# A change to a kernel

A Trainium2 kernel in raw Bass. Each change is traced through the code before it is run; then its result is given, and at the end why.

## The inputs

From the reference program:

~~~python
kernel_name = 'mk_gnn_resnorm_d4_gnn_r32_eda0b3'
~~~

The reference program's inputs, by name, type and shape:

~~~text
x: float32 [3125, 64]
src: int32 [100000]
dst: int32 [100000]
edge_attr_16: float32 [100000, 16]
edge_attr_64: float32 [100000, 64]
edge_attr_9: float32 [100000, 9]
edge_type_64: int32 [100000]
edge_weight1: float32 [100000, 1]
L0_gnn_W_l: float32 [64, 64]
L0_gnn_b_l: float32 [64]
L0_gnn_W_r: float32 [64, 64]
L0_gnn_b_r: float32 [64]
L0_gnn_W_e: float32 [16, 64]
L0_gnn_att: float32 [4, 16]
L0_gnn_bias: float32 [64]
L0_gnn_gamma: float32 [64]
L0_gnn_beta: float32 [64]
L1_gnn_Wq: float32 [64, 128]
L1_gnn_Cqk: float32 [64, 9, 128]
L1_gnn_Cv: float32 [64, 9, 128]
L1_gnn_k_w1: float32 [64, 64]
L1_gnn_k_b1: float32 [64]
L1_gnn_k_w2: float32 [64, 128]
L1_gnn_k_b2: float32 [128]
L1_gnn_v_w1: float32 [64, 64]
L1_gnn_v_b1: float32 [64]
L1_gnn_v_w2: float32 [64, 128]
L1_gnn_v_b2: float32 [128]
L1_gnn_W_out: float32 [128, 64]
L1_gnn_W_self: float32 [64, 64]
L1_gnn_gamma: float32 [64]
L1_gnn_beta: float32 [64]
L2_gnn_Wq: float32 [64, 64]
L2_gnn_bq: float32 [64]
L2_gnn_Wk: float32 [64, 64]
L2_gnn_bk: float32 [64]
L2_gnn_Wv: float32 [64, 64]
L2_gnn_bv: float32 [64]
L2_gnn_Wo: float32 [64, 64]
L2_gnn_bo: float32 [64]
L2_gnn_Wf: float32 [64, 64]
L2_gnn_bf: float32 [64]
L2_gnn_gamma: float32 [64]
L2_gnn_beta: float32 [64]
L3_gnn_basis: float32 [64, 64, 64]
L3_gnn_comp: float32 [64, 64]
L3_gnn_bias: float32 [64]
L3_gnn_res_w: float32 [64, 64]
L3_gnn_res_b: float32 [64]
L3_gnn_gamma: float32 [64]
L3_gnn_beta: float32 [64]
~~~

## The kernel

This version passes the check below. Parts that the changes do not touch are left out, as marked.

~~~python
import concourse.bass as bass
from concourse import mybir
from contextlib import ExitStack
F32 = mybir.dt.float32
# ... lines 5 to 10 stand in the diff
NODES, EDGES, D = 3125, 100000, 64
P = 128
K = 25
NP = NODES // K
NPAD = P * K
C = 8
J = 784
NCH = J // C
EPAD = P * J
# ... lines 20 to 22 left out
HEADS = [4, 8, 4, 4]
SUMS = [68, 136, 68, 64]
# ... lines 25 to 30 stand in the diff
for _n, _w in (("W_l", 64), ("W_r", 64), ("Wq1", 128), ("W_self", 64), ("k_w1", 64), ("v_w1", 64), ("Wk", 64),
               ("Wv", 64), ("Wq2", 64), ("Wf", 64), ("Wo", 64), ("res_w", 64), ("comp", 64)):
    W_COLS[_n] = (_at, _at + _w)
    _at += _w
W_ALL = _at
V_NAMES = ["b_l", "b_r", "zero_q0", "zero_q1", "zero_s", "bk", "bv", "bq", "bf", "att", "bias0", "gamma0", "beta0",
# ... lines 37 to 43 stand in the diff
        scratch[name] = nc.dram_tensor(name, shape, dt, kind="Internal").ap()
        return scratch[name]
    xl_tab, xr_tab = dram("xl_tab", [NPAD, 64]), dram("xr_tab", [NPAD, 64])
    x1_tab, q1_tab = dram("x1_tab", [NPAD, 128]), dram("q1_tab", [NPAD, 128])
    kv_tab, q2_tab = dram("kv_tab", [NPAD, 128]), dram("q2_tab", [NPAD, 64])
    rel_tab = dram("rel_tab", [NPAD * RELS, 64])
    scan_tabs = [dram(f"scan{l}", [EPAD, ROW[l]]) for l in range(4)]
    carry_tabs = [dram(f"carry{l}", [NPAD, ROW[l]]) for l in range(4)]
    relidx = dram("relidx", [P, J], I32)
    spread = dram("spread", [EPAD, 64])
# ... lines 54 to 60 left out
    with top:
        def sb(name, shape, dt=F32, ctx=top):
            return ctx.enter_context(nc.sbuf_tensor(unique(name), shape, dt))
# ... lines 64 to 67 left out
        WO_T = sb("WO_T", [P, 64])
        RESW_T = sb("RESW_T", [64, 64])
        COMP_T = sb("COMP_T", [64, 64])
        IDENT = sb("IDENT", [P, P])
# ... lines 72 to 75 left out
        END_AT = sb("END_AT", [P, K], I32)
        START_AT = sb("START_AT", [P, K], I32)
        FIRST_DST = sb("FIRST_DST", [P, 1], I32)
        CARRY_AT = sb("CARRY_AT", [P, 1], I32)
        PASS = sb("PASS", [P, 1])
        SC = [sb(f"SC{b}", [P, max(ROW), 1 + C]) for b in range(2)]
        parked = top.enter_context(nc.semaphore("parked"))
# ... lines 83 to 87 left out
        def phase_semaphore(name):
            sem = nc.alloc_semaphore(unique(name))
# ... lines 90 to 97 left out
        class Steps:
            def __init__(self, eng, sem, base=0):
# ... lines 100 to 104 left out
            def wait(self, back=0):
                self.eng.wait_ge(self.sem, self.base + (self.n - back))
# ... lines 107 to 109 left out
        def chunks(eng, step, peeled=2):
            for t in range(peeled):
                step(t, t // 2, t % 2, t == 0, False)
            with eng.Fori(peeled // 2, NCH // 2 - 1) as n:
                step(n * 2, n, 0, False, False)
                step(n * 2 + 1, n, 1, False, False)
            step(NCH - 2, NCH // 2 - 1, 0, False, False)
            step(NCH - 1, NCH // 2 - 1, 1, False, True)
        def all_chunks(step):
            for t in range(NCH):
                step(t, t // 2, t % 2, t == 0, t == NCH - 1)
        def wait(eng, sem, value):
            if not isinstance(value, int) or value > 0:
                eng.wait_ge(sem, value)
                if eng is nc.sync and not isinstance(value, int):
                    eng.sem_inc(parked, 1)
# ... lines 126 to 141 left out
        with ExitStack() as ctx:
            def s(name):
                return phase_semaphore(name)
# ... lines 145 to 152 left out
            AT_SEG = sb("AT_SEG", [P, KT], I32, ctx)
# ... lines 154 to 165 left out
            with nc.Block() as block:
# ... lines 167 to 198 left out
                def _(pool):
# ... lines 200 to 203 left out
                    nc.gpsimd.affine_select(out=IDENT[:, :], in_=IDENT[:, :], compare_op=ALU.not_equal, fill=1.0,
                                            base=0, pattern=[[-1, P]], channel_multiplier=1).then_inc(consts, 1)
                    nc.gpsimd.memset(ZERO[:, :], 0.0).then_inc(zeroed, 1)
                    for l in range(4):
                        at = sum(ROW[:l])
                        nc.gpsimd.memset(NULL[:, at:at + SUMS[l]], 0.0).then_inc(nulled, 1)
                        nc.gpsimd.memset(NULL[:, at + SUMS[l]:at + ROW[l]], NEG).then_inc(nulled, 1)
                    for part, (k0, k1) in enumerate(PARTS):
                        pool.wait_ge(seg_known, min(part, len(SEARCH) - 1) + 1)
                        for k in range(k0, k1):
                            pool.indirect_dma_start(
                                out=GS[:, k, :], out_offset=None, in_=segments,
                                in_offset=bass.IndirectOffsetOnAxis(ap=AT_SEG[:, k:k + 1], axis=0),
# ... lines 217 to 277 left out
                def _(pe):
                    pe.wait_ge(diagonal, 1)
                    nc.tensor.matmul(FB[:, 0:SEGS], ONES[:, :], FD[:, :, :].rearrange("p q c -> p (q c)"),
                                     start=True, stop=True).then_inc(firsts_out, 1)
# ... lines 282 to 288 stand in the diff
                def s(name):
                    return phase_semaphore(name)
                XT = sb("XT", [64, NPAD], F32, ctx)
                TAB = sb("TAB", [P, K, n_out], F32, ctx)
                doubles = [tab for tab, at, _ in tables if at is None]
# ... lines 294 to 298 left out
                if relations is not None:
                    whi_all, wlo_all = relations
# ... lines 301 to 306 stand in the diff
                with nc.Block() as block:
                    @block.tensor
                    def _(pe):
                        for g, (k0, m) in enumerate(GROUPS):
                            if g >= 2:
                                pe.wait_ge(t_copied, g - 1)
                            for c in range(m):
                                last = nc.tensor.transpose(PT[g % 2][0:64, c * P:(c + 1) * P], X[:, k0 + c, :],
                                                           IDENT[:, :])
                            last.then_inc(t_done, 1)
                        for u, (k0, m) in enumerate(units):
                            pe.wait_ge(t_copied, min((k0 + m - 1) // 4 + 1, len(GROUPS)))
                            if u >= 4:
                                pe.wait_ge(m_copied, u - 3)
# ... lines 321 to 336 left out
                    def _(act):
                        for g, (k0, m) in enumerate(GROUPS):
# ... lines 339 to 346 stand in the diff
                                  .then_inc(rel_hi, 1)
                    @block.vector
                    def _(v):
                        if doubles:
                            nc.vector.tensor_copy(XD[:, :, :], X[:, :, :].rearrange("p k f -> p (k f)").unsqueeze(2)
                                                  .to_broadcast([P, K * D, 2])).then_inc(doubled, 1)
                        for u, (k0, m) in enumerate(units):
                            v.wait_ge(m_done, u + 1)
                            nc.vector.tensor_tensor(
                                TAB[:, k0:k0 + m, :],
                                PO[u % 4][:, 0:m * n_out].rearrange("p (k n) -> p k n", k=m),
                                biases.unsqueeze(1).to_broadcast([P, m, n_out]), ALU.add).then_inc(m_copied, 1)
                        if keep is not None:
# ... lines 360 to 367 stand in the diff
                                                        whi_all[:, :, 8 * g:8 * g + 8].bitcast(F32),
# ... lines 369 to 374 stand in the diff
                                pool.wait_ge(m_copied, k // per + 1)
                                pool.indirect_dma_start(
                                    out=spread_tab, in_=TAB[:, k, spread_at:spread_at + width], in_offset=None,
                                    out_offset=bass.IndirectOffsetOnAxis(ap=START_AT[:, k:k + 1], axis=0),
                                    bounds_check=EPAD - 1, oob_is_err=False).then_inc(scattered, 16)
                            pool.wait_ge(scattered, 16 * K)
                    @block.sync
                    def _(sp):
# ... lines 383 to 386 left out
                        if relations is not None:
                            for a in range(2):
                                sp.dma_start(BASIS[:, 64 * a:64 * a + 64, :], basis).then_inc(basis_in, 16)
                        made = [(tab, at, width) for tab, at, width in tables if at is not None]
                        k0 = 0
                        for ready in (len(units) // 2, len(units)):
                            sp.wait_ge(m_copied, ready)
                            k1 = min(ready * per, K)
                            for tab, at, width in made:
                                sp.dma_start(tab.rearrange("(p k) f -> p k f", k=K)[:, k0:k1, :],
                                             TAB[:, k0:k1, at:at + width]).then_inc(stored, 16)
# ... lines 398 to 400 left out
        def project_relations(WHI, WLO):
            with ExitStack() as ctx:
                def s(name):
                    return phase_semaphore(name)
# ... lines 405 to 418 left out
                with nc.Block() as block:
# ... lines 420 to 486 left out
                    def _(v):
                        def split(g):
# ... lines 489 to 491 left out
                            nc.vector.tensor_tensor(lo, PT[g % 2][64:128, 0:m * P], lo.bitcast(F32),
                                                    ALU.subtract).then_inc(t_split, 1)
# ... lines 494 to 506 left out
                        for r in range(4):
                            m = min(8 * r + 8, K) - 8 * r
                            v.wait_ge(res_done, r + 1)
                            nc.vector.tensor_tensor(
                                KEEP[:, 8 * r:8 * r + m, :], PT[r % 2][:, 0:m * 64].rearrange("p (k n) -> p k n", k=m),
                                vec("res_b").unsqueeze(1).to_broadcast([P, m, 64]), ALU.add).then_inc(res_copied, 1)
# ... lines 513 to 527 left out
        class Edges:
            def __init__(self, ctx, layer, tables, indices):
                self.layer, self.tables, self.indices = layer, tables, indices
                self.H, self.R = HEADS[layer], SUMS[layer]
                self.FE = self.H * CH
                self.weights = self.R > self.FE
# ... lines 534 to 540 stand in the diff
                self.G = [self.pair(f"G{g}", [P, C, w]) for g, (_, w, _) in enumerate(tables)]
# ... lines 542 to 567 left out
                self.rows_in = [[self.sem(f"rows{g}_in{b}") for b in range(2)] for g in range(len(tables))]
                self.ready, self.a_steps, self.b_steps = self.sem("ready"), self.sem("a_steps"), self.sem("b_steps")
                self.args_ready, self.exps_ready = self.sem("args_ready"), self.sem("exps_ready")
                self.decays_ready, self.scanned = self.sem("decays_ready"), self.sem("scanned")
# ... lines 572 to 591 left out
            def sem(self, name):
                return phase_semaphore(name)
            def pair(self, name, shape, dt=F32):
                return [sb(f"{name}{b}", shape, dt, self.ctx) for b in range(2)]
# ... lines 596 to 598 left out
            def bank(self, name):
                return self.ctx.enter_context(nc.psum_tensor(unique(name), [P, 512], F32))
# ... lines 601 to 611 left out
            def first_rows(self, pool, table):
                pool.indirect_dma_start(out=self.FIRST[:, :], out_offset=None, in_=table,
                                        in_offset=bass.IndirectOffsetOnAxis(ap=FIRST_DST[:, 0:1], axis=0))\
                    .then_inc(self.first_in, 16)
            def load_spread(self, sp, t, n, b, first):
                if not first:
                    wait(sp, self.raw_turned, t - 1)
                sp.dma_start(self.RAW[b][:, :, :], row_view(spread, t)).then_inc(self.raw_in[b], 16)
            def turn(self, act, t, n, b, first):
                wait(act, self.raw_in[b], (n + 1) * 16)
                if not first:
                    if self.layer == 0:
                        wait(act, self.expanded, t)
                        wait(act, self.scanned, t - 1)
# ... lines 626 to 632 left out
                nc.scalar.activation(self.XI[b][:, :, 1:1 + C], self.RAW[b][:, :, :].rearrange("p j f -> p f j"),
                                     ACT.Copy).then_inc(self.raw_turned, 1)
                if self.layer == 2:
                    self.same_factors(act, t, b, first)
                else:
                    nc.scalar.activation(self.HOLD[b][:, :, 1:1 + C],
                                         SAME[:, bass.ds(t * C, C)].unsqueeze(1).to_broadcast([P, 64, C]),
                                         ACT.Copy).then_inc(self.held, 1)
# ... lines 641 to 657 left out
            def gathers(self, pool):
                def step(t, n, b, first, last):
                    wait(pool, self.idx_in[b], (n + 1) * (16 * len(self.indices)))
                    if not first:
                        if self.layer == 0:
                            wait(pool, self.weighted, t - 1)
# ... lines 664 to 670 stand in the diff
                                in_offset=bass.IndirectOffsetOnAxis(ap=self.IDX[which][b][:, c:c + 1], axis=0),
                            ).then_inc(self.rows_in[g][b], 16)
                chunks(pool, step)
# ... lines 674 to 680 stand in the diff
            def maxima(self, v, st, t, n, b, first):
# ... lines 682 to 697 left out
            def sums(self, v, t, n, b, first, rows, weight=None):
# ... lines 699 to 703 left out
                if weight is None:
                    w = self.EX[b][:, 1, :, :].unsqueeze(2).to_broadcast([P, H, CH, C])
                    ins = nc.vector.tensor_tensor(
                        self.MSG[:, 0:FE, 1:1 + C].rearrange("p (h c) j -> p h c j", c=CH),
                        rows.rearrange("p j (h c) -> p h c j", c=CH), w, ALU.mult)
                    if self.layer == 0:
                        ins.then_inc(self.weighted, 1)
# ... lines 711 to 723 left out
                nc.vector.tensor_tensor_scan(flat(SC[b][:, 0:R, :]), flat(self.DEC[b][:, :, :]),
                                             flat(self.MSG[:, :, :]), 0.0, ALU.mult, ALU.add)\
                    .then_inc(self.scanned, 1)
                wait(v, self.scanned, t + 1)
# ... lines 728 to 785 left out
        def edges_0(src_ap):
            with ExitStack() as ctx:
# ... lines 788 to 808 left out
                with nc.Block() as block:
# ... lines 810 to 889 left out
                        def step(t, n, b, first, last):
                            if first:
                                wait(pe, we_in, 16)
                                project_attributes(0, 0, 0, True)
                                wait(pe, w_in, 16 * 4)
                                hide(0, 0, 0, True)
                                wait(pe, b2_in, 16 * 4)
                            weigh(t, b, 0, first)
                            if not last:
                                project_attributes(t + 1, n + b, 1 - b, False)
                                hide(t + 1, n + b, 1 - b, False)
                            weigh(t, b, 1, False)
# ... lines 902 to 921 left out
                        def step(t, n, b, first, last):
                            if first:
                                e.turn(act, 0, 0, 0, True)
                                wait(act, w_in, 16 * 4)
                                rectify(0, 0)
                            if not last:
                                e.turn(act, t + 1, n + b, 1 - b, False)
                            if not first:
                                take_weights(t - 1, before(n, b), 1 - b, 1)
                                e.store_rows(act, t - 1, before(n, b), 1 - b, t < 3)
                            e.factors(act, t, n, b, first)
                            if not last:
                                e.carry_maxima(act, t, b)
                                breaks(t + 1)
                            take_weights(t, n, b, 0)
                            if not last:
                                rectify(t + 1, 1 - b)
# ... lines 939 to 943 left out
                    def _(v):
# ... lines 945 to 960 left out
                        def logits(t, n, b, first):
# ... lines 962 to 964 left out
                            wait(v, e.rows_in[0][b], (n + 1) * (16 * C))
# ... lines 966 to 979 left out
                        def step(t, n, b, first, last):
                            if first:
                                e.expand(v, 0, 0, 0, True)
                                add_own(0, 0)
                            logits(t, n, b, first)
                            if not last:
                                e.expand(v, t + 1, n + b, 1 - b, False)
                            e.sums(v, t, n, b, first, e.G[0][b][:, :, :])
# ... lines 988 to 1093 stand in the diff
                            st.then(nc.vector.tensor_reduce(e.LG[:, :, 0:C].rearrange("p h j -> p j h"),
                                                            e.T1[:, :, :].rearrange("p j (h c) -> p j h c", c=CH),
                                                            AX.X, ALU.add))
                            if not first:
                                wait(v, e.exps_ready, t)
# ... lines 1099 to 1116 stand in the diff
                EW_IN = sb("EW_IN", [P, J], F32, ctx)
                EW = ctx.enter_context(nc.psum_tensor(unique("EW"), [P, 1024], F32))
                ew_in, ew_turned = e.sem("ew_in"), e.sem("ew_turned")
                with nc.Block() as block:
                    @block.sync
                    def _(sp):
                        def step(t, n, b, first, last):
                            e.load_indices(sp, t, n, b, first)
                            if first:
                                sp.dma_start(EW_IN[:, :], ew).then_inc(ew_in, 16)
# ... lines 1127 to 1133 left out
                        def step(t, n, b, first, last):
                            e.factors(act, t, n, b, first)
                            e.store_rows(act, t, n, b, first)
# ... lines 1137 to 1139 left out
                    def _(v):
# ... lines 1141 to 1147 left out
                        def step(t, n, b, first, last):
                            wait(v, e.rows_in[0][b], (n + 1) * (16 * C))
                            e.sums(v, t, n, b, first, e.G[0][b][:, :, :], EW[:, bass.ds(t * C, C)])
                        chunks(v, step)
        def edges_1(src_ap):
            with ExitStack() as ctx:
# ... lines 1154 to 1157 left out
                SRC = sb("SRC", [P, J], I32, ctx)
# ... lines 1159 to 1176 left out
                src_in, flagged, broken = e.sem("src_in"), e.sem("flagged"), e.sem("broken")
# ... lines 1178 to 1180 left out
                with nc.Block() as block:
# ... lines 1182 to 1187 left out
                        def step(t, n, b, first, last):
                            if not first:
                                wait(sp, made, t * 2 - 2)
                            if t == 1:
                                wait(sp, e.rows_in[0][0], 16 * C)
                            for h in range(2):
                                sp.dma_start(SHB[b][h:P:2, :, :].rearrange("p k n -> p (k n)"),
                                             ea9t[bass.ds(t, 1), h, 0:4 * C * P].to_broadcast([64, 4 * C * P]))\
                                  .then_inc(sh_in[b], 16)
                            if not first:
                                wait(sp, q_steps, (t - 1) * (C - 1) + 1)
                                wait(sp, asked, t - 1)
                            sp.dma_start(Q[b][:, :, :], row_view(spread_q, t)).then_inc(q_in[b], 16)
                            if not first:
                                wait(sp, made, t * 2 - 1)
                            sp.dma_start(SH_LAST[:, :], ea9t[bass.ds(t, 1), 0, 4 * C * P:5 * C * P]
                                         .to_broadcast([P, C * P])).then_inc(last_in, 16)
                            if not first:
                                wait(sp, col_used, t * 2 - 2)
                            sp.dma_start(WKV[b][:, :, :], row_view(wkv_tab, t)).then_inc(wkv_in[b], 16)
                        all_chunks(step)
                    @block.gpsimd
                    def _(pool):
                        pool.indirect_dma_start(out=FIRST_Q[:, :], out_offset=None, in_=q1_tab,
                                                in_offset=bass.IndirectOffsetOnAxis(ap=FIRST_DST[:, 0:1], axis=0))\
# ... lines 1213 to 1230 left out
                        def step(t, n, b, first, last):
                            wait(pool, turned, t - 1)
                            for col in range(C):
                                if col == 4:
                                    if t >= 4:
                                        messages(t - 4, n - 2, b)
                                    if t >= 1:
                                        low_part(t - 1, 1 - b)
                                at = t * C + col
                                pool.indirect_dma_start(
                                    out=e.G[0][b][:, col, :], out_offset=None, in_=x1_tab,
                                    in_offset=bass.IndirectOffsetOnAxis(ap=SRC[:, at:at + 1], axis=0),
                                ).then_inc(e.rows_in[0][b], 16)
# ... lines 1244 to 1276 left out
                        def step(t, n, b, first, last):
                            if first:
                                turn(0, 0, 0, True)
                            column(t, b, 0, first)
                            if not last:
                                turn(t + 1, n + b, 1 - b, False)
                            for c in range(1, C):
                                column(t, b, c, first)
# ... lines 1285 to 1321 left out
                        def step(t, n, b, first, last):
                            if not first:
                                e.factors(act, t - 1, before(n, b), 1 - b, isinstance(t, int) and t == 1)
                                e.carry_maxima(act, t - 1, 1 - b)
                            nc.scalar.activation(e.BR[:, :, 1:1 + C], BREAK[:, t * C:t * C + C].unsqueeze(1)
                                                 .to_broadcast([P, 8, C]), ACT.Copy).then_inc(broken, 1)
                            if t + 2 < NCH:
                                flags(t + 2)
                            if not last:
                                split_last(t + 1, 1 - b)
                            if t >= 2:
                                wait(act, rest_scanned, t - 1)
                                e.store_rows(act, t - 2, n - 1, b, t < 4)
                            if t >= 1:
                                decays(t - 1, 1 - b)
                                send_weights(t - 1, 1 - b)
# ... lines 1338 to 1478 left out
        def finish_layer(layer):
# ... lines 1480 to 1485 left out
            with ExitStack() as ctx:
                def s(name):
                    return phase_semaphore(name)
                def bank(name):
                    return ctx.enter_context(nc.psum_tensor(unique(name), [P, 512], F32))
# ... lines 1491 to 1512 left out
                MERGES = GROUPS if project_agg else GROUPS[0:5] + [(20, 5)]
# ... lines 1514 to 1531 left out
                with nc.Block() as block:
                    @block.gpsimd
                    def _(pool):
                        carry_at = 6 if layer == 1 else 4
                        for k in range(K):
                            if k == carry_at:
                                pool.wait_ge(carry_nulled[layer], 16 * NULL_PARTS[layer])
                                pool.wait_ge(c_row, groups)
                                pool.indirect_dma_start(
                                    out=tab, in_=CROW[:, :], in_offset=None,
                                    out_offset=bass.IndirectOffsetOnAxis(ap=CARRY_AT[:, 0:1], axis=0),
                                    bounds_check=NPAD - 1, oob_is_err=False).then_inc(carried, 16)
                            pool.indirect_dma_start(
                                out=GN[:, k, :], out_offset=None, in_=scan_tabs[layer],
                                in_offset=bass.IndirectOffsetOnAxis(ap=END_AT[:, k:k + 1], axis=0),
# ... lines 1547 to 1561 left out
                    def _(pe):
# ... lines 1563 to 1580 left out
                        for g, (k0, m) in enumerate(MERGES):
                            if project_agg:
                                weights = WO_T[:, :] if layer == 1 else wcol("Wo")
# ... lines 1584 to 1659 left out
                    def _(v):
# ... lines 1661 to 1795 left out
                        for g, (k0, m) in enumerate(MERGES):
# ... lines 1797 to 1800 left out
                            else:
                                v.wait_ge(rows_in[g], 16 * m)
# ... lines 1803 to 1848 left out
        project(wcol("Wq1", "W_self"), 192, vec("zero_q0", 3), [(q1_tab, 0, 128), (x1_tab, None, 128)], 128, 0,
                spread_q, 128)
        end_phase()
        edges_1(src)
        end_phase()
        finish_layer(1)
        end_phase()
# ... lines 1856 to 1865 stand in the diff
        project_relations(WHI, WLO)
        rel_weights.close()
# ... lines 1868 to 1875 left out
def kernel(**inputs):
# ... lines 1877 to 1881 left out
    def padded(v, rows):
        return np.concatenate([v, np.zeros((rows - v.shape[0],) + v.shape[1:], v.dtype)])
# ... lines 1884 to 1886 left out
    w64 = np.concatenate([a["L0_gnn_W_l"], a["L0_gnn_W_r"], a["L1_gnn_Wq"], a["L1_gnn_W_self"], a["L1_gnn_k_w1"],
                          a["L1_gnn_v_w1"], a["L2_gnn_Wk"], a["L2_gnn_Wv"], a["L2_gnn_Wq"], a["L2_gnn_Wf"],
                          a["L2_gnn_Wo"], a["L3_gnn_res_w"], a["L3_gnn_comp"]], axis=1)
    we8 = np.zeros((C, 16, C, D), f32)
    for c in range(C):
        we8[c, :, c, :] = a["L0_gnn_W_e"]
    w2 = np.zeros((P, 256), f32)
    w2[0:64, 0:128], w2[64:128, 128:256] = a["L1_gnn_k_w2"], a["L1_gnn_v_w2"]
    arrays = {
        "x": padded(a["x"], NPAD),
        "dst_shifted": np.concatenate([np.full(1, -1, np.int32), dst, np.full(EPAD - EDGES + J, NODES, np.int32)]),
        "src": padded(a["src"].astype(np.int32), EPAD).reshape(P, J),
        "ea16t": padded(a["edge_attr_16"], EPAD).reshape(P, NCH, C, 16).transpose(1, 2, 3, 0).reshape(NCH, P, P),
        "ea64t": padded(a["edge_attr_64"], EPAD).reshape(P, NCH, C // 2, 2, 64).transpose(1, 3, 4, 2, 0)
                 .reshape(NCH, P, 4 * P),
        "ea9t": padded(np.concatenate([a["edge_attr_9"], np.zeros((EDGES, 1), f32)], axis=1), EPAD)
# ... lines 1903 to 1908 stand in the diff
                .reshape(SH, 64, 256)),
        "w1": np.concatenate([np.concatenate([a["L1_gnn_k_w1"], a["L1_gnn_v_w1"]], axis=1)] * 2),
        "w2": w2,
        "b1": np.concatenate([a["L1_gnn_k_b1"], a["L1_gnn_v_b1"]]).reshape(P, 1),
        "b2": np.concatenate([a["L1_gnn_k_b2"], a["L1_gnn_v_b2"]]).reshape(1, 256),
        "wout": a["L1_gnn_W_out"],
        "vecs": np.concatenate([np.zeros(64, f32) if n is None else a[n].reshape(64) for n in _VECS])
                .reshape(1, V_ALL),
# ... lines 1917 to 1925 left out
    graph_kernel(nc, out=out, **args)
    r = run_bass_kernel_spmd(nc, [arrays], core_ids=[0])
    return r.results[0]["out"]
~~~

## The check

Each version is built for the chip and then run in the instruction-level simulator with its race detector on. The run must end, and the outputs must be finite and agree with the reference within bounds. A version can fail by a data race, a semaphore race, a deadlock, NaN or inf, wrong values, a read of memory that it has not written, or a refusal by the build. The simulator fills memory that was never written with NaN and refuses most reads of bytes that still belong to an earlier tile.

## Change 1, to the kernel above

~~~diff
--- before.py
+++ after.py
@@ -5,6 +5,7 @@
 I32 = mybir.dt.int32
 BF16 = mybir.dt.bfloat16
 F32R = mybir.dt.float32r
+U16 = mybir.dt.uint16
 ALU = mybir.AluOpType
 ACT = mybir.ActivationFunctionType
 AX = mybir.AxisListType
@@ -25,6 +26,14 @@
 ROW = [s + h for s, h in zip(SUMS, HEADS)]
 NEG = -1.0e30
 GROUPS = [(k, min(4, K - k)) for k in range(0, K, 4)]
+PICK_FROM = 2
+BATCHES = (NCH - PICK_FROM) // 3
+def picks(t):
+    return 0 if t < PICK_FROM else 2 if (t - PICK_FROM) % 3 == 2 else 1
+PICKED = [(t, c) for t in range(NCH) for c in range(C - picks(t), C)]
+PICK_AT = [sum(picks(q) for q in range(t)) for t in range(NCH)]
+ROWS_AT = [sum(C - picks(q) for q in range(t % 2, t + 1, 2)) for t in range(NCH)]
+assert len(PICKED) == 4 * BATCHES
 assert NP * K == NODES and NCH % 2 == 0 and EPAD >= EDGES
 W_COLS = {}
 _at = 0
@@ -37,7 +46,7 @@
            "gamma1", "beta1", "bo", "gamma2", "beta2", "bias3", "res_b", "gamma3", "beta3"]
 V_AT = {n: i * 64 for i, n in enumerate(V_NAMES)}
 V_ALL = 64 * len(V_NAMES)
-def graph_kernel(nc, x, dst_shifted, src, ea16t, ea64t, ea9t, etype, ew, w64, we8, cfix, w1, w2, b1, b2, wout, vecs, basis,
+def graph_kernel(nc, x, dst_shifted, src, ea16t, ea64t, ea9t, etype, ew, src4, w64, we8, cfix, w1, w2, b1, b2, wout, vecs, basis,
                  out):
     scratch = {}
     def dram(name, shape, dt=F32):
@@ -282,7 +291,7 @@
                     pe.wait_ge(loaded, 64)
                     nc.tensor.transpose(PR[0][0:64, 0:64], wcol("res_w"), IDENT[0:64, 0:64]).then_inc(tposed, 1)
                     nc.tensor.transpose(PR[1][0:64, 0:64], wcol("comp"), IDENT[0:64, 0:64]).then_inc(tposed, 1)
-        def project(weights, n_out, biases, tables, keep, spread_at=None, spread_tab=spread, width=64, relations=None):
+        def project(weights, n_out, biases, tables, keep, spread_at=None, spread_tab=spread, width=64, relations=None, pieces=None):
             per = 512 // n_out
             units = [(k, min(per, K - k)) for k in range(0, K, per)]
             with ExitStack() as ctx:
@@ -301,6 +310,12 @@
                     BASIS = sb("BASIS", [64, P, 64], F32, ctx)
                     PW = [ctx.enter_context(nc.psum_tensor(unique(f"PW{b}"), [P, 512], F32)) for b in range(2)]
                     basis_in, rel_w, rel_hi, rel_lo = s("basis_in"), s("rel_w"), s("rel_hi"), s("rel_lo")
+                if pieces is not None:
+                    KV3, NODE16 = pieces
+                    REST = sb("REST", [P, K, 128], F32, ctx)
+                    NODE = sb("NODE", [P, K], I32, ctx)
+                    numbered, kv_high, kv_rest, kv_middle, kv_low = (s("numbered"), s("kv_high"), s("kv_rest"),
+                                                                     s("kv_middle"), s("kv_low"))
                 scattered = s("scattered")
                 t_done, t_copied, m_done, m_copied, stored = (s("t_done"), s("t_copied"), s("m_done"),
                                                               s("m_copied"), s("stored"))
@@ -339,8 +354,14 @@
                             act.wait_ge(t_done, g + 1)
                             nc.scalar.activation(XT[:, k0 * P:(k0 + m) * P], PT[g % 2][0:64, 0:m * P], ACT.Copy)\
                               .then_inc(t_copied, 1)
+                        if pieces is not None:
+                            act.wait_ge(m_copied, len(units))
+                            nc.scalar.activation(KV3[:, :, 0, :], TAB[:, :, 0:128], ACT.Copy).then_inc(kv_high, 1)
                         if relations is not None:
                             for g in range(8):
+                                if pieces is not None and g == 1:
+                                    act.wait_ge(kv_rest, 1)
+                                    nc.scalar.activation(KV3[:, :, 1, :], REST[:, :, :], ACT.Copy).then_inc(kv_middle, 1)
                                 act.wait_ge(rel_w, g + 1)
                                 nc.scalar.activation(whi_all[:, :, 8 * g:8 * g + 8],
                                                      PW[g % 2][:, :].rearrange("i (o r) -> i r o", o=8), ACT.Copy)\
@@ -360,8 +381,19 @@
                             v.wait_ge(m_copied, len(units))
                             nc.vector.tensor_copy(KEEP[:, :, :], TAB[:, :, keep:keep + 64])\
                               .then_inc(m_copied, 1)
+                        if pieces is not None:
+                            v.wait_ge(numbered, 1)
+                            nc.vector.tensor_copy(NODE16[:, :, :], NODE[:, :].unsqueeze(2).to_broadcast([P, K, P]))\
+                              .then_inc(numbered, 1)
+                            v.wait_ge(kv_high, 1)
+                            nc.vector.tensor_tensor(REST[:, :, :], TAB[:, :, 0:128], KV3[:, :, 0, :], ALU.subtract)\
+                              .then_inc(kv_rest, 1)
                         if relations is not None:
                             for g in range(8):
+                                if pieces is not None and g == 2:
+                                    v.wait_ge(kv_middle, 1)
+                                    nc.vector.tensor_tensor(KV3[:, :, 2, :], REST[:, :, :], KV3[:, :, 1, :],
+                                                            ALU.subtract).then_inc(kv_low, 1)
                                 v.wait_ge(rel_hi, g + 1)
                                 nc.vector.tensor_tensor(wlo_all[:, :, 8 * g:8 * g + 8],
                                                         PW[g % 2][:, :].rearrange("i (o r) -> i r o", o=8),
@@ -369,6 +401,8 @@
                                                         ALU.subtract).then_inc(rel_lo, 1)
                     @block.gpsimd
                     def _(pool):
+                        if pieces is not None:
+                            nc.gpsimd.iota(NODE[:, :], [[1, K]], base=0, channel_multiplier=K).then_inc(numbered, 1)
                         if spread_at is not None:
                             pool.wait_ge(spread_zeroed, 16 * BLANKS)
                             for k in range(K):
@@ -534,7 +568,6 @@
                 self.running_max = layer < 2
                 self.ctx = ctx
                 self.N_READY = (10, 8, 7, 7)[layer]
-                self.gathered = C - 1 if layer == 2 else C
                 H, R = self.H, self.R
                 self.MS = [SC[b][:, R:R + H, :] for b in range(2)]
                 self.IDX = {n: self.pair(f"IDX_{n}", [P, C], I32) for n in indices}
@@ -664,7 +697,7 @@
                         else:
                             wait(pool, self.scanned, t - 1)
                     pool.sem_inc(parked, 1)
-                    for c in range(self.gathered):
+                    for c in range(C):
                         for g, (tab, _, which) in enumerate(self.tables):
                             pool.indirect_dma_start(
                                 out=self.G[g][b][:, c, :], out_offset=None, in_=tab,
@@ -674,7 +707,7 @@
             def load_indices(self, sp, t, n, b, first):
                 if not first:
                     for g in range(len(self.tables)):
-                        wait(sp, self.rows_in[g][b], n * (16 * self.gathered))
+                        wait(sp, self.rows_in[g][b], n * (16 * C))
                 for name, source in self.indices.items():
                     sp.dma_start(self.IDX[name][b][:, :], source[:, bass.ds(t * C, C)])\
                       .then_inc(self.idx_in[b], 16)
@@ -988,106 +1021,113 @@
                             if not last:
                                 add_own(t + 1, 1 - b)
                         chunks(v, step)
-        def edges_2(src_ap):
+        def edges_2(src_ap, src4_ap, KV3, NODE16):
             with ExitStack() as ctx:
-                e = Edges(ctx, 2, [(kv_tab, 128, "src")], {"src": src_ap})
+                e = Edges(ctx, 2, [(kv_tab, 128, "src")], {})
                 N = slice(0, NP)
                 SRC = sb("SRC", [P, J], I32, ctx)
-                SRC_F = sb("SRC_F", [P, NCH], F32, ctx)
-                NODE, NODE_F = sb("NODE", [P, K], I32, ctx), sb("NODE_F", [P, K], F32, ctx)
-                KV = sb("KV", [P, K, 128], F32, ctx)
-                HOT = sb("HOT", [P, K, P], F32, ctx)
-                SPREAD, PICK = e.bank("SPREAD"), e.bank("PICK")
-                src_in, kv_in, numbered, cast = e.sem("src_in"), e.sem("kv_in"), e.sem("numbered"), e.sem("cast")
-                src_spread, picked, placed = e.sem("src_spread"), e.sem("picked"), e.sem("placed")
-                hot = [e.sem("hot_low"), e.sem("hot_high")]
-                low_read = e.sem("low_read")
-                HALVES = (slice(0, 13), slice(13, K))
+                SRC4, ID16 = e.pair("SRC4", [P, 4 * P], I32), e.pair("ID16", [P, 4 * P], U16)
+                HOT = e.pair("HOT", [P, K, 4 * P], BF16)
+                TURNED = sb("TURNED", [P, 4 * P], F32, ctx)
+                PICK, BACK = e.bank("PICK"), e.bank("BACK")
+                src_in, narrowed, compared = e.sem("src_in"), e.sem("narrowed"), e.sem("compared")
+                src4_in = [e.sem(f"src4_in{b}") for b in range(2)]
+                picked, taken, turned_back, placed = e.sem("picked"), e.sem("taken"), e.sem("turned_back"), e.sem("placed")
                 with nc.Block() as block:
                     @block.sync
                     def _(sp):
+                        def load_sources(i):
+                            wait(sp, narrowed, i - 1)
+                            sp.dma_start(SRC4[i % 2][:, :], src4_ap[i:i + 1, :].to_broadcast([P, 4 * P]))\
+                              .then_inc(src4_in[i % 2], 16)
                         sp.dma_start(SRC[:, :], src_ap).then_inc(src_in, 16)
+                        load_sources(0)
+                        load_sources(1)
                         def step(t, n, b, first, last):
-                            e.load_indices(sp, t, n, b, first)
                             e.load_spread(sp, t, n, b, first)
-                            if first:
-                                sp.dma_start(KV[N, :, :], kv_tab[0:NODES, :].rearrange("(p k) f -> p k f", k=K))\
-                                  .then_inc(kv_in, 16)
+                            if t % 3 == 0 and t // 3 + 2 < BATCHES:
+                                load_sources(t // 3 + 2)
                         all_chunks(step)
                     @block.gpsimd
                     def _(pool):
-                        nc.gpsimd.iota(NODE[:, :], [[1, K]], base=0, channel_multiplier=K).then_inc(numbered, 1)
                         e.first_rows(pool, q2_tab)
-                        e.gathers(pool)
+                        wait(pool, src_in, 16)
+                        def step(t, n, b, first, last):
+                            wait(pool, e.scanned, t - 1)
+                            for c in range(C - picks(t)):
+                                pool.indirect_dma_start(
+                                    out=e.G[0][b][:, c, :], out_offset=None, in_=kv_tab,
+                                    in_offset=bass.IndirectOffsetOnAxis(ap=SRC[:, t * C + c:t * C + c + 1], axis=0),
+                                ).then_inc(e.rows_in[0][b], 16)
+                        all_chunks(step)
                     @block.tensor
                     def _(pe):
-                        wait(pe, cast, 2)
-                        wait(pe, kv_in, 16)
-                        def spread_sources(t):
-                            wait(pe, hot[1], t)
-                            nc.tensor.matmul(SPREAD[:, 0:P], SRC_F[:, t:t + 1].to_broadcast([P, P]), IDENT[:, :],
-                                             start=True, stop=True).then_inc(src_spread, 1)
-                        spread_sources(0)
-                        def step(t, n, b, first, last):
-                            wait(pe, hot[0], t + 1)
-                            wait(pe, placed, t)
-                            for k in range(0, 13):
-                                ins = nc.tensor.matmul(PICK[:, 0:128], HOT[N, k, :], KV[N, k, :], start=(k == 0),
-                                                       stop=False)
-                            ins.then_inc(low_read, 1)
-                            wait(pe, hot[1], t + 1)
-                            if not last:
-                                spread_sources(t + 1)
-                            for k in range(13, K):
-                                ins = nc.tensor.matmul(PICK[:, 0:128], HOT[N, k, :], KV[N, k, :], start=False,
-                                                       stop=(k == K - 1))
+                        for i in range(BATCHES):
+                            wait(pe, compared, 4 * i + 4)
+                            wait(pe, taken, i)
+                            for piece in range(3):
+                                for k in range(K):
+                                    ins = nc.tensor.matmul(PICK[:, :], KV3[N, k, piece, :], HOT[i % 2][N, k, :],
+                                                           start=(piece == 0 and k == 0), stop=(piece == 2 and k == K - 1))
                             ins.then_inc(picked, 1)
-                        all_chunks(step)
+                            wait(pe, taken, i + 1)
+                            wait(pe, placed, 3 * i)
+                            for q in range(4):
+                                ins = nc.tensor.transpose(BACK[:, q * P:(q + 1) * P], TURNED[:, q * P:(q + 1) * P],
+                                                          IDENT[:, :])
+                            ins.then_inc(turned_back, 1)
                     @block.scalar
                     def _(act):
+                        def narrow(i):
+                            wait(act, src4_in[i % 2], (i // 2 + 1) * 16)
+                            wait(act, compared, 4 * (i - 1))
+                            nc.scalar.activation(ID16[i % 2][:, :], SRC4[i % 2][:, :], ACT.Copy).then_inc(narrowed, 1)
+                        def take(i):
+                            wait(act, picked, i + 1)
+                            wait(act, turned_back, i)
+                            nc.scalar.activation(TURNED[:, :], PICK[:, :], ACT.Copy).then_inc(taken, 1)
+                        def place(t, b):
+                            at, m = PICK_AT[t] % 4, picks(t)
+                            wait(act, turned_back, PICK_AT[t] // 4 + 1)
+                            wait(act, e.scanned, t - 1)
+                            nc.scalar.activation(e.G[0][b][:, C - m:C, :],
+                                                 BACK[:, at * P:(at + m) * P].rearrange("p (c f) -> p c f", c=m),
+                                                 ACT.Copy).then_inc(placed, 1)
+                        narrow(0)
+                        narrow(1)
                         wait(act, e.ready, e.N_READY)
-                        def place(t, b):
-                            wait(act, picked, t + 1)
-                            wait(act, e.scanned, t - 1)
-                            nc.scalar.activation(e.G[0][b][:, C - 1, :], PICK[:, 0:128], ACT.Copy).then_inc(placed, 1)
                         def step(t, n, b, first, last):
                             if first:
                                 e.turn(act, t, n, b, True)
-                                place(0, 0)
                             e.factors(act, t, n, b, first)
                             if not last:
+                                if picks(t + 1) and PICK_AT[t + 1] % 4 == 0:
+                                    take(PICK_AT[t + 1] // 4)
                                 e.turn(act, t + 1, n + b, 1 - b, False)
-                                place(t + 1, 1 - b)
+                                if picks(t + 1):
+                                    place(t + 1, 1 - b)
                             e.store_rows(act, t, n, b, first)
+                            if t % 3 == 2 and t // 3 + 2 < BATCHES:
+                                narrow(t // 3 + 2)
                         all_chunks(step)
                         e.drain_stores(act)
                     @block.vector
                     def _(v):
+                        def compare(i, q):
+                            wait(v, narrowed, i + 1)
+                            wait(v, picked, i - 1)
+                            nc.vector.tensor_tensor(HOT[i % 2][N, :, q * P:(q + 1) * P],
+                                                    ID16[i % 2][N, q * P:(q + 1) * P].unsqueeze(1).to_broadcast([NP, K, P]),
+                                                    NODE16[N, :, :], ALU.is_equal).then_inc(compared, 1)
                         e.constants(nc.vector)
-                        wait(v, numbered, 1)
-                        nc.vector.tensor_copy(NODE_F[:, :], NODE[:, :]).then_inc(cast, 1)
-                        wait(v, src_in, 16)
-                        nc.vector.tensor_copy(SRC_F[:, :], SRC[:, :].rearrange("p (t c) -> p t c", c=C)[:, :, C - 1])\
-                          .then_inc(cast, 1)
-                        wait(v, cast, 2)
+                        for q in range(4):
+                            compare(0, q)
                         wait(v, e.ready, e.N_READY)
-                        def compare(t, half):
-                            ks = HALVES[half]
-                            m = ks.stop - ks.start
-                            if half == 0:
-                                wait(v, src_spread, t + 1)
-                                wait(v, low_read, t)
-                            else:
-                                wait(v, picked, t)
-                            nc.vector.tensor_tensor(HOT[N, ks, :], SPREAD[N, 0:P].unsqueeze(1).to_broadcast([NP, m, P]),
-                                                    NODE_F[N, ks].unsqueeze(2).to_broadcast([NP, m, P]), ALU.is_equal)\
-                              .then_inc(hot[half], 1)
-                        compare(0, 0)
-                        compare(0, 1)
                         def scores(t, n, b, first):
                             st = Steps(v, e.a_steps, t * 2)
-                            wait(v, e.rows_in[0][b], (n + 1) * (16 * e.gathered))
-                            wait(v, placed, t + 1)
+                            wait(v, e.rows_in[0][b], ROWS_AT[t] * 16)
+                            if picks(t):
+                                wait(v, placed, t - PICK_FROM + 1)
                             st.then(nc.vector.tensor_tensor(e.T1[:, :, :], e.G[0][b][:, :, 0:64],
                                                             e.XE[b][:, :, 1:1 + C].rearrange("p f j -> p j f"),
                                                             ALU.mult))
@@ -1099,18 +1139,19 @@
                             nc.vector.tensor_scalar(e.ARG[:, 1, :, :], e.LG[:, :, 0:C], -5.0 * D ** 0.5, 5.0 * D ** 0.5,
                                                     ALU.max, ALU.min).then_inc(e.args_ready, 1)
                         def step(t, n, b, first, last):
+                            if t < PICK_FROM:
+                                ahead = [(1, 2 * t), (1, 2 * t + 1)]
+                            else:
+                                i, r = divmod(t - PICK_FROM, 3)
+                                ahead = [(i + 2, q) for q in ((0, 1), (2,), (3,))[r] if i + 2 < BATCHES]
                             e.expand(v, t, n, b, first)
-                            more = not isinstance(t, int) or t + 2 < NCH
-                            if first:
-                                compare(1, 0)
-                                compare(1, 1)
                             scores(t, n, b, first)
-                            if more:
-                                compare(t + 2, 0)
+                            if ahead:
+                                compare(*ahead[0])
                             e.sums(v, t, n, b, first, e.G[0][b][:, :, 64:128])
-                            if more:
-                                compare(t + 2, 1)
-                        chunks(v, step)
+                            if ahead[1:]:
+                                compare(*ahead[1])
+                        all_chunks(step)
         def edges_3():
             with ExitStack() as ctx:
                 e = Edges(ctx, 3, [(rel_tab, 64, "rel")], {"rel": relidx})
@@ -1856,10 +1897,14 @@
         rel_weights = ExitStack()
         WHI = sb("WHI", [P, RELS, 64], F32R, rel_weights)
         WLO = sb("WLO", [P, RELS, 64], F32R, rel_weights)
+        layer_2 = ExitStack()
+        KV3 = sb("KV3", [P, K, 3, 128], BF16, layer_2)
+        NODE16 = sb("NODE16", [P, K, P], U16, layer_2)
         project(wcol("Wk", "Wf"), 256, vec("bk", 4), [(kv_tab, 0, 128), (q2_tab, 128, 64)], 192,
-                128, relations=(WHI, WLO))
+                128, relations=(WHI, WLO), pieces=(KV3, NODE16))
         end_phase()
-        edges_2(src)
+        edges_2(src, src4, KV3, NODE16)
+        layer_2.close()
         end_phase()
         finish_layer(2)
         end_phase()
@@ -1903,6 +1948,8 @@
                 .reshape(P, NCH, C, 5, 2).transpose(1, 4, 3, 2, 0).reshape(NCH, 2, 5 * C * P),
         "etype": padded(a["edge_type_64"].astype(np.int32), EPAD).reshape(P, J),
         "ew": padded(a["edge_weight1"], EPAD).reshape(P, J),
+        "src4": np.stack([padded(a["src"].astype(np.int32), EPAD).reshape(P, J)[:, t * C + c] for t, c in PICKED])
+                .reshape(BATCHES, 4 * P),
         "w64": w64,
         "we8": we8.reshape(P, C * D),
         "cfix": paired(np.concatenate([a["L1_gnn_Cqk"].transpose(1, 0, 2), a["L1_gnn_Cv"].transpose(1, 0, 2)], axis=2)
~~~

### Trace

1. The diff in order.
 - Constants: U16, `PICK_FROM = 2`, `BATCHES`, `picks`, `PICKED`, `PICK_AT`, `ROWS_AT`; a new input `src4`.
 - `project`: `pieces` adds REST, NODE and semaphores `numbered`, `kv_high`, `kv_rest`, `kv_middle`, `kv_low`. ScalarE, VectorE and GpSimd gain instructions on KV3 and NODE16.
 - `Edges`: `gathered` goes, and the loops use C.
 - `edges_2`: indices become `{}`; SRC_F, NODE_F, KV and SPREAD go; SRC4, ID16, HOT (bf16 pair), TURNED and BACK come. All five engine programs change, and VectorE moves from `chunks` to `all_chunks`.
 - Call site: the `layer_2` stack holds KV3 and NODE16. Host: the `src4` array.

2. Constants. NCH = 784/8 = 98, so BATCHES = 96//3 = 32. `picks` gives 0, 0, then 1, 1, 2 repeating, which is 4 per three chunks and 128 in all; the assert holds. PICK_AT[2..5] = 0, 1, 2, 4, so `at` is 0, 1, 2, 0 and at + m reaches at most 4. For t = 4, PICKED lists c = 6, 7, and `C - m:C` is 6:8. `src4` becomes 32 rows of 4*128, with column q*P + p. The layout agrees.

3. `project`. With n_out = 256, per is 2 and there are 13 units. ScalarE waits m_copied >= 13, then writes KV3 high. VectorE waits `numbered` 1 (iota), writes NODE16, waits `kv_high`, writes REST. Could these circle? ScalarE at g = 1 waits `kv_rest`, which VectorE gives before its relations loop; VectorE at g = 2 waits `kv_middle`, which ScalarE gives at g = 1 before its own copy. The order high, rest, middle, low runs forward. Node numbering is p*K + k in both iota and TAB. Three bf16 pieces carry the fp32 value, so values look sound.

4. Operands. `matmul(PICK[:, :], KV3[N, k, piece, :], HOT[i % 2][N, k, :])` has K = 125, M = 128, N = 512, bf16 in and fp32 out, exactly one 2 KiB bank. The transposes are fp32 [128,128] into BACK, four per bank. ScalarE and VectorE write u16 and bf16 only in SBUF, where the Trainium skill's PSUM rule on 4-byte writes does not apply. iota is on GpSimd and SBUF. Two banks replace two banks. The SBUF total cannot be formed, because many allocations are left out; HOT is 2*25600 B, and KV3 plus NODE16 are 25600 B.

5. Gather counts. ROWS_AT for t = 4 is 8 + 7 + 6 = 21, while t = 2 gives 15. Pool waits `scanned` t - 1 before gathering t, so chunk t + 2 cannot add to `rows_in[b]` before the scores of t have passed. This closes the question of increments from a later chunk.

6. Buffer reuse.
 - SRC4: `wait(sp, narrowed, i - 1)` covers narrow(i-2).
 - ID16: compared >= 4(i-1) covers all four compares of i-2.
 - HOT: picked >= i-1 covers the matmuls of i-2.
 - PICK: taken >= i. TURNED: turned_back >= i.
 - BACK: placed >= 3i, with three places per batch.
 - G columns: place waits scanned t-1.
 Each is enough for safety.

7. Liveness at the start. ScalarE issues narrow(0) and narrow(1) (no blocking `compared` term), so `narrowed` reaches 2. VectorE does compare(0,0..3), so `compared` = 4. PE runs batch 0, so `picked` = 1, then waits `taken` 1.
 Chunk 0: ScalarE does turn(0), factors(0), turn(1), store_rows(0). VectorE does scores(0), compare(1,0), sums(0), compare(1,1). compare(1,·) needs `narrowed` 2, which is there.
 Chunk 1: ScalarE does factors(1), then `take(PICK_AT[2] // 4)` = take(0), turn(2), place(2), store_rows(1). VectorE does scores(1), compare(1,2), sums(1), compare(1,3). All of these proceed.

8. Chunk 2, VectorE. `i, r = divmod(0, 3)` gives i = 0, r = 0, so ahead = [(2,0), (2,1)]. The issue order is expand(2), scores(2), compare(2,0), sums(2), compare(2,1). compare(2,0) begins with `wait(v, narrowed, i + 1)`, that is `narrowed` >= 3. scores(2) passes because place(2) gave `placed` 1.
 Who gives the third `narrowed`? Only `narrow(2)`, and the ScalarE loop issues it under `if t % 3 == 2 and t // 3 + 2 < BATCHES: narrow(t // 3 + 2)`, with t = 2: 2 % 3 = 2, 0 + 2 = 2. It comes at the end of ScalarE's step 2.

9. Chunk 2, ScalarE: `e.factors(act, 2, …)`, turn(3), place(3), `e.store_rows(act, t, n, b, first)` with t = 2, then narrow(2). place(3) needs turned_back 1 and scanned 2, both there. Does store_rows(2) need the scan of chunk 2? Its body is left out. The callers show which chunk it stores: `edges_1` puts `wait(act, rest_scanned, t - 1)` before `e.store_rows(act, t - 2, …)`, so store_rows(x) follows x + 1 scans; and `edges_3` calls factors(t) then store_rows(t) with no wait between, so the wait for scan t must be inside. Chunk x's rows lie in SC[b], which `tensor_tensor_scan` in sums(x) writes, and a DMA queued by ScalarE needs a ScalarE wait for them.

10. Joining steps 8 and 9. VectorE sits at compare(2,0) waiting for `narrowed` 3; sums(2), holding scan 2, stands behind it. ScalarE sits in store_rows(2) waiting for `scanned` 3; narrow(2) stands behind it. The Trainium skill calls the ScalarE and VectorE queues strict FIFO, so neither can pass its blocked instruction. Could another engine supply either count? `narrowed` is raised only by narrow, and `scanned` only by the scan. The cycle closes on every schedule. The removed version's compare(t+2, 0) before sums waited `src_spread` and `low_read`, given by PE with no ScalarE store in the path. A middle trip, t = 5, would pair compare(3,0) with narrow(3) in the same way.

11. Remaining places. Sync's load_sources(2) at t = 0 waits `narrowed` 1, so `src4_in[0]` reaches 32 early; the data is ready and only narrow(2)'s position holds it. `layer_2.close()` frees after edges_2 and above `rel_weights`, in stack order.

12. Weighing. The values, buffer reuse and operands hold. The circular wait at chunk 2 of layer 2 is met on every schedule, before any output exists. The only unseen support is the wait inside store_rows, which the callers make necessary. The forecast is a hang.

Verdict before the run: it deadlocks (chance of passing: 5 in 100).

### Result

The version deadlocked.

~~~text
DeadlockException: Deadlock detected!
simulate(): machine quiescent with 5 timeline(s) still parked — deadlock:
  Core 0: ACT waits for DVE, DVE waits for ACT.
  The program has branches, so an instruction said to be still to come may never run.
  Core 0: ACT is stuck at I-19307 (EventSemaphore, just before kernel.py:811): scanned_3 (Sem120) is 2 and must be >= 3. DVE I-21568 (TensorScalarPtr, kernel.py:757) would add 1, but comes 5 instructions after I-21561, where DVE is stuck; 95 more instructions would add to it.
  Core 0: DVE is stuck at I-21561 (EventSemaphore, just before kernel.py:1119): narrowed (Sem133) is 2 and must be >= 3. ACT I-19313 (Activation, kernel.py:1084) would add 1, but comes 4 instructions after I-19307, where ACT is stuck; 29 more instructions would add to it.
  Core 0: PE is stuck at I-16749 (EventSemaphore, just before kernel.py:1076): taken (Sem138) is 1 and must be >= 2. ACT I-19344 (Activation, kernel.py:1088) would add 1, but comes 23 instructions after I-19307, where ACT is stuck; 30 more instructions would add to it.
  Core 0: SP is stuck at I-14279 (DMACopy, kernel.py:652): raw_turned_2 (Sem127) is 4 and must be >= 5. ACT I-19323 (Activation, kernel.py:666) would add 1, but comes 10 instructions after I-19307, where ACT is stuck; 93 more instructions would add to it.
  Core 0: PL is stuck at I-14618 (RegisterMove, just before kernel.py:1058): scanned_3 (Sem120) is 2 and must be >= 3. DVE I-21568 (TensorScalarPtr, kernel.py:757) would add 1, but comes 5 instructions after I-21561, where DVE is stuck; 95 more instructions would add to it.
~~~

## Trying a fix

Step 10 found it: ACT waits at store_rows(2) for `scanned_3` 3 (it is 2), DVE at compare(2, 0) for `narrowed` 3 (it is 2). narrow(2) must precede the blocking store; hoisting it alone opens the circle and keeps the early compare. PE, SP and PL only follow.

~~~diff
--- before.py
+++ after.py
@@ -1107,7 +1107,7 @@
                                 if picks(t + 1):
                                     place(t + 1, 1 - b)
-                            e.store_rows(act, t, n, b, first)
                             if t % 3 == 2 and t // 3 + 2 < BATCHES:
                                 narrow(t // 3 + 2)
+                            e.store_rows(act, t, n, b, first)
                         all_chunks(step)
                         e.drain_stores(act)
~~~

For batch i, narrow now needs only `compared` 4(i-1), complete by chunk 3i-8, and a load issued at Sync step 3i-6; compare(i, 0) stands at chunk 3i-4, so no scan of that chunk is needed. place before it needs only the preceding scan. No count or allocation changes. The risk is a wrong value or a race in code not yet run, such as the three-piece selection, or a left-out wait in turn. Chance of passing: 88 in 100.

The patched version passed the check.

The run confirms the cure; the patched version was not run on a chip. Every compare keeps its place. The 30 stores of chunks 2, 5, ... 89 now queue behind a narrow. "must precede the blocking store" is too strong: a compare(2, 0) moved after sums(2) would open the circle too. "place before it needs only the preceding scan" omits `turned_back`. That `turn` needs no later scan rested on left-out lines.

## Why change 1 failed

An increment must not stand behind a wait that its own waiter satisfies only after waiting for that increment; the code gives this rule. Before the change, compare(t + 2, 0) needed from ScalarE nothing beyond place(t), for which scores(t) had already waited. The skill's strict FIFO for both engines means a chip would hang too (not run).

The trace in hindsight. The forecast of a hang was right, and by the true cause: steps 8 to 10 joined the two waits.

Step 10 is false at "given by PE with no ScalarE store in the path". PE's step t + 1 has `wait(pe, placed, t)` with its own t, so it needs place(t), which ScalarE issued behind store_rows(t-2). In the old code scores(t) waited `placed` t + 1 before that compare, so place(t) was already done and the old order held no cycle. Step 1 is loose too: GpSimd's new instruction in `project` is the iota that writes NODE, not KV3 or NODE16.

Step 9 inferred the wait inside `store_rows`, whose body is left out, from its callers in `edges_1` and `edges_3`; the message settles it. The patched version passed, which bears out the values and buffer reuse that steps 2 to 6 found sound.

To carry over. When a change adds or moves a producer or its consumer, write both engines' issue order for the uses before the loop and for each kind of use inside it, and check that the producing instruction does not stand behind a wait on work that follows the consumer's wait. Here the uses of narrow(0) and narrow(1) pass, and the first one issued inside the loop, narrow(2), does not.
